# A change to a kernel

A Trainium2 kernel in raw Bass. Each change is traced through the code before it is run; then its result is given, and at the end why.

## The inputs

From the reference program:

~~~python
kernel_name = 'mk_adaln_d2_jaxref_r8_6b6791'
~~~

The reference program's inputs, by name, type and shape:

~~~text
L0_attn_x: float32 [1, 1024, 256]
L0_attn_wq: float32 [256, 2048]
L0_attn_bq: float32 [2048]
L0_attn_wkv: float32 [256, 1024]
L0_attn_bkv: float32 [1024]
L0_attn_wo: float32 [2048, 256]
L0_ffn_w_router: float32 [256, 128]
L0_ffn_w_gate: float32 [256, 1024]
L0_ffn_w_up: float32 [256, 1024]
L0_ffn_w_down: float32 [128, 256]
L0_ffn_amplitudes: float32 [128, 8, 2]
L0_ffn_expert_scale: float32 [128]
L0_ffn_shared_w_gate: float32 [256, 256]
L0_ffn_shared_w_up: float32 [256, 256]
L0_ffn_shared_w_down: float32 [256, 256]
L0_c: float32 [1, 256]
L0_wmod: float32 [256, 1536]
L1_attn_Wq: float32 [256, 256]
L1_attn_bq: float32 [256]
L1_attn_Wk: float32 [256, 256]
L1_attn_bk: float32 [256]
L1_attn_Wv: float32 [256, 256]
L1_attn_bv: float32 [256]
L1_attn_Wo: float32 [256, 256]
L1_attn_bo: float32 [256]
L1_ffn_gate_w: float32 [8, 256]
L1_ffn_gate_b: float32 [8]
L1_ffn_w1: bfloat16 [8, 176, 256]
L1_ffn_w2: bfloat16 [8, 256, 176]
L1_ffn_w3: bfloat16 [8, 176, 256]
L1_ffn_sw1: bfloat16 [176, 256]
L1_ffn_sw2: bfloat16 [256, 176]
L1_ffn_sw3: bfloat16 [176, 256]
L1_c: float32 [1, 256]
L1_wmod: float32 [256, 1536]
~~~

## The kernel

This version passes the check below. Parts that the changes do not touch are left out, as marked.

~~~python
from contextlib import ExitStack
import concourse.bass as bass
from concourse import mybir
P = 128
F32 = mybir.dt.float32
BF16 = mybir.dt.bfloat16
U32 = mybir.dt.uint32
ALU = mybir.AluOpType
ACT = mybir.ActivationFunctionType
AX = mybir.AxisListType
LN_EPS = 1e-5
TOP_EPS = 1e-8
GATE_FLOOR = 0.25
def build_program(nc, d, out):
    S, E = d["x"].shape
    NT = S // P
    KE = E // P
    HQ = d["wq"].shape[1] // P
    NG = d["wkv"].shape[1] // (2 * P)
    QPG = HQ // NG
# ... lines 21 to 25 left out
    INTER, NE = 176, 8
    HID = INTER * (NE + 1)
    KH = -(-HID // P)
# ... lines 29 to 31 left out
    with ExitStack() as ctx:
        def sb(name, shape, dt=F32):
            return ctx.enter_context(nc.sbuf_tensor(name, shape, dt))
        def sem(name):
            return ctx.enter_context(nc.semaphore(name))
        x = sb("x", [P, NT, E])
        hT = sb("hT", [P, KE, S])
# ... lines 39 to 48 left out
        tmp = sb("tmp", [P, 2, 512])
        gates = sb("gates", [P, 2, 2, E])
        modcol = sb("modcol", [P, 2, 8])
        ident = sb("ident", [P, P])
# ... lines 53 to 90 left out
        h_hl = slot(0, 1).bitcast(BF16).rearrange("p (w k n) -> p w k n", w=2, k=KE)
# ... lines 92 to 107 left out
        w1b = k_region[:, 0:HID].bitcast(BF16).rearrange("p (k n) -> p k n", k=KE)
        w3b = k_region[:, HID:2 * HID].bitcast(BF16).rearrange("p (k n) -> p k n", k=KE)
        w2b = v_region[:, 0:KH * E // 2].bitcast(BF16).rearrange("p (k n) -> p k n", k=KH)
        w1a_f = v_region[:, 1664:1664 + KE * 4 * E].rearrange("p (k n) -> p k n", k=KE)
        w1a = wo_region[:, 0:KE * 4 * E].bitcast(BF16).rearrange("p (w k n) -> p w k n", w=2, k=KE)
        b1a = wo_region[:, 2048:2048 + 4 * E]
        ropeC = wo_region[:, 3072:3072 + NT * D1].rearrange("p (t n) -> p t n", t=NT)
        ropeS = wo_region[:, 3200:3200 + NT * D1].rearrange("p (t n) -> p t n", t=NT)
        gwf = wo_region[:, 3328:3328 + KE * NE].rearrange("p (k n) -> p k n", k=KE)
        gbB = wo_region[:, 3344:3344 + NE]
        iota1 = wo_region[:, 3352:3352 + NE]
# ... lines 119 to 132 left out
        aT = pt_region[:, 2048:2048 + 512].bitcast(BF16).rearrange("p (b w n) -> p b w n", b=2, w=2)
        ytmp = pt_region[:, 2560:2816]
        gbo = pt_region[:, 2816:3072]
        hc = slot(1, 3)[:, 0:2 * HID].rearrange("p (b n) -> p b n", b=2)
        hcT = slot(3, 5)[:, 0:2 * KH * P].bitcast(BF16).rearrange("p (b w n) -> p b w n", b=2, w=2)
        th1 = slot(5, 6)[:, 0:704].rearrange("p (b n) -> p b n", b=2)
        a1 = slot(5, 6)[:, 704:1408].rearrange("p (b n) -> p b n", b=2)
        cw = slot(6, 7)[:, 0:NT * NE].rearrange("p (t n) -> p t n", t=NT)
        g_s = slot(6, 7)[:, 256:320]
        g_a = slot(6, 7)[:, 320:384]
# ... lines 143 to 145 left out
        g_x = slot(6, 7)[:, 576:640]
        g_i = slot(6, 7)[:, 640:704]
        g_u = slot(6, 7)[:, 704:768].bitcast(U32)
        g_r = slot(6, 7)[:, 768:832]
        psS = ctx.enter_context(nc.psum_tensor("psS", [P, 4, 512], F32))
        psT = ctx.enter_context(nc.psum_tensor("psT", [P, 2, 512], F32))
        psO = ctx.enter_context(nc.psum_tensor("psO", [P, 512], F32))
        psM = ctx.enter_context(nc.psum_tensor("psM", [P, 512], F32))
# ... lines 154 to 157 left out
        loaded = {n: sem("loaded_" + n) for n in names_loaded}
# ... lines 159 to 168 left out
        var_ready = sem("var_ready")
# ... lines 170 to 172 left out
        hT_ready = sem("hT_ready")
        hlo_ready = sem("hlo_ready")
# ... lines 175 to 221 left out
        prod2_ready = sem("prod2_ready")
        prod2_used = sem("prod2_used")
        qkr_ready = sem("qkr_ready")
        av_ready = sem("av_ready")
        shuffled = [sem(f"shuffled{t}") for t in range(NT)]
        a_T = sem("a_T")
        a_hi = sem("a_hi")
# ... lines 229 to 235 stand in the diff
        sq_ready = sem("sq_ready")
        chunk_ps = sem("chunk_ps")
        chunk_tanh = sem("chunk_tanh")
        chunk_used = sem("chunk_used")
        hc_T = sem("hc_T")
        hc_hi = sem("hc_hi")
        hc_lo = sem("hc_lo")
        moe_ps = sem("moe_ps")
        x_out = sem("x_out")
# ... lines 245 to 250 left out
        for u in range(NU):
            chunk_end.append((chunk_end[-1] if u else 0) + len(chunks(unit(u)[0])))
# ... lines 253 to 259 left out
        EXPERTS_LEFT = range(len([1 for n_ in range(NSTEP) if expert_steps(n_)]), NT + 2)
        def at(st_, first):
            i = (st_ - first) // HQ
            return i if st_ >= first and (st_ - first) % HQ == 0 and i < NT else None
        MOD = [(0, 0), (0, 1), (0, 2), (1, 0), (1, 1), (1, 2)]
        MOD_AT = [None] + [NKV + 4 + 5 * n_ for n_ in range(5)]
        WSPLIT = [(NT - 1) * HQ + 1 + 2 * n_ for n_ in range(6)]
# ... lines 267 to 272 stand in the diff
            sp.dma_start(cs[:, :], d["cs"]).then_inc(loaded["cs"], 16)
            xv = d["x"].rearrange("(t p) n -> p t n", p=P)
            wm = [d[f"wmod{n}"].rearrange("(k p) n -> p k n", p=P) for n in range(2)]
            sp.dma_start(wmod[:, 0, :, 0:2 * E], wm[0][:, :, 0:2 * E]).then_inc(loaded["wmod0a"], 16)
            sp.dma_start(x[:, 0:4, :], xv[:, 0:4, :]).then_inc(loaded["xa"], 16)
            sp.dma_start(ident[:, :], d["ident"]).then_inc(loaded["ident"], 16)
# ... lines 279 to 309 left out
            sp.dma_start(w1b, d["w1"].rearrange("(k p) n -> p k n", p=P)).then_inc(loaded["w1"], 16)
            sp.dma_start(w3b, d["w3"].rearrange("(k p) n -> p k n", p=P)).then_inc(loaded["w3"], 16)
            sp.wait_ge(pv, NGR)
            sp.dma_start(w1a_f, d["w1a"].rearrange("(k p) n -> p k n", p=P)).then_inc(loaded["w1a"], 16)
            full = HID // P
            sp.dma_start(w2b[:, 0:full, :], d["w2"][0:full * P, :].rearrange("(k p) n -> p k n", p=P)) \
                .then_inc(loaded["w2"], 16)
            sp.dma_start(w2b[0:HID - full * P, full, :], d["w2"][full * P:HID, :]).then_inc(loaded["w2"], 16)
            sp.wait_ge(wo_done, NT)
            sp.dma_start(b1a, d["b1a"].partition_broadcast(P)).then_inc(loaded["b1a"], 16)
            sp.dma_start(ropeC, d["ropeC"].rearrange("p (t n) -> p t n", t=NT)).then_inc(loaded["rope"], 16)
            sp.dma_start(ropeS, d["ropeS"].rearrange("p (t n) -> p t n", t=NT)).then_inc(loaded["rope"], 16)
            sp.dma_start(gwf, d["gw"].rearrange("(k p) n -> p k n", p=P)).then_inc(loaded["gw"], 16)
            sp.dma_start(gbB, d["gb"].partition_broadcast(P)).then_inc(loaded["gw"], 16)
            sp.dma_start(iota1, d["iota"][:, 0:NE].partition_broadcast(P)).then_inc(loaded["gw"], 16)
# ... lines 325 to 335 left out
            for t in range(NT):
                sp.wait_ge(x_out, t + 1)
# ... lines 338 to 340 left out
        def _(pool):
            g = nc.gpsimd
            n = [0]
            def link(ins):
                n[0] += 1
                ins.then_inc(po_chain, 1)
                pool.wait_ge(po_chain, n[0])
            link(g.memset(mhalf[:, :], -0.5))
            link(g.memset(half[:, :], 0.5))
            pool.wait_ge(var_ready, 1)
            g.tensor_tensor(rstd0[:, :], ve0[:, :], mhalf[:, :], ALU.pow).then_inc(rstd_ready, 1)
            def rstd_of(q):
                pool.wait_ge(var_ready, q - NT + 2)
                g.tensor_tensor(rstd[:, q % 2:q % 2 + 1], ve[:, q % 2:q % 2 + 1], mhalf[:, 0:1], ALU.pow) \
                    .then_inc(rstd_ready, 1)
            for u in range(NU):
# ... lines 357 to 359 left out
                g.tensor_tensor(probs[:, u % 4, 0:w], probs[:, u % 4, 0:w],
                                rinv[:, u % 4:u % 4 + 1].to_broadcast([P, w]), ALU.mult).then_inc(normed, 1)
# ... lines 362 to 364 left out
            def tree_sum(t):
# ... lines 366 to 371 left out
                g.tensor_tensor(mcat[:, b, 0:P], tree[:, 512:640], tree[:, 640:768], ALU.add).then_inc(basis_sum, 1)
            def weigh_values(t):
# ... lines 374 to 380 left out
                g.tensor_tensor(prod2[t % 2][:, 0:2048].rearrange("p (t h d) -> p t h d", t=H1, h=HPE),
                                eb[:, 0:HPE, :].rearrange("p h t -> p t h").unsqueeze(3)
                                .to_broadcast([P, H1, HPE, D1]),
                                vv.unsqueeze(2).to_broadcast([P, H1, HPE, D1]), ALU.mult).then_inc(prod2_ready, 1)
                hm = H1 - HPE - HDV
                g.tensor_tensor(prod2[t % 2][:, 2048:2048 + hm * 256].rearrange("p (h d t) -> p h d t", h=hm, d=D1),
                                eb[:, HPE:H1 - HDV, :].unsqueeze(2).to_broadcast([P, hm, D1, H1]),
                                vv.rearrange("p t d -> p d t").unsqueeze(1).to_broadcast([P, hm, D1, H1]),
                                ALU.mult).then_inc(prod2b_ready, 1)
            for t in range(NT + 2):
                if t == NT + 1:
                    weigh_values(0)
                if t >= 2:
                    rstd_of(2 * NT + t - 2)
                if t < NT:
# ... lines 396 to 407 stand in the diff
            act.wait_ge(loaded["cs"], 16)
            s.activation(cth[:, :], cs[:, :], ACT.Tanh, scale=0.5).then_inc(cond_tanh, 1)
            def norm_out(q, ps, layer, which, halves):
                i = q % NT
                act.wait_ge(xn_T, q + 1)
                for k in range(KE):
                    o = which * 4
                    sh = modcol[:, layer, o + k:o + k + 1]
                    sc_ = modcol[:, layer, o + 2 + k:o + 3 + k]
                    src = ps[:, k * P:(k + 1) * P]
                    s.activation(hT[:, k, i * P:(i + 1) * P], src, ACT.Identity, bias=sh, scale=sc_) \
                        .then_inc(hT_ready, 1)
                    if halves:
                        s.activation(h_hl[:, 0, k, i * P:(i + 1) * P], src, ACT.Identity, bias=sh, scale=sc_) \
                            .then_inc(hT_ready, 1)
            act.wait_ge(mod_done, 1)
            for i in range(NT):
                norm_out(i, psT[:, i % 2, :], 0, 0, False)
            for m in range(NKV):
# ... lines 427 to 431 left out
                else:
                    s.activation(v_hl[:, 0, a, :], tmp[:, m % 2, :], ACT.Copy).then_inc(tmp_used, 1)
            for c in range(4):
                act.wait_ge(wo_loaded[c], 16)
                s.activation(wo_hl[:, 0, 4 * c:4 * c + 4, :], wo_stage[:, c % 2, :, :], ACT.Copy).then_inc(wo_hi, 1)
            def weights_high(n_):
                if n_ < 4:
                    m, k = n_ // 2, n_ % 2
                    act.wait_ge(loaded["wgu"], 32)
                    s.activation(wgu[:, 0, m, k, :], wgu_f[:, m, k, :], ACT.Copy).then_inc(w_hi, 1)
                elif n_ == 4:
                    act.wait_ge(loaded["wsh"], 32)
                    s.activation(wsh[:, 0, :, :], wsh_f, ACT.Copy).then_inc(w_hi, 1)
                else:
                    act.wait_ge(loaded["wdn"], 32)
                    s.activation(wdn[:, 0, 0, :], wdn_f[:, 0, :], ACT.Copy).then_inc(w_hi, 1)
                    s.activation(wdn[:, 0, 1:3, :], wdn_f[:, 1:3, :], ACT.Copy, scale=0.5).then_inc(w_hi, 1)
            nh = [0]
            def attention(st_):
                G = (st_ - 11) // QPG
                if (st_ - 11) % QPG == 0 and 0 <= G < NGR:
# ... lines 453 to 455 left out
                    s.activation(oT[:, 0, (G % NG) * QPG:(G % NG + 1) * QPG, :],
                                 psO[:, :].rearrange("p (h n) -> p h n", h=QPG), ACT.Copy).then_inc(oT_hi, 1)
                if LAG <= st_ < NU + LAG:
                    u = st_ - LAG
                    i, h = unit(u)
                    G = u // QPG
# ... lines 462 to 490 left out
                if (i := at(st_, 33)) is not None:
                    act.wait_ge(coT_ps, i + 1)
                    s.activation(coeffT, psM[:, P:2 * P], ACT.Copy).then_inc(coT_ready, 1)
            def experts0(t):
                for j in range(3):
                    if j == 2:
                        if t >= 2:
                            norm_out(2 * NT + t - 2, psO[:, 256:512], 1, 0, True)
                        if 1 <= t <= NT:
                            b = (t - 1) % 2
                            act.wait_ge(mix_T, t)
                            s.activation(mcT[:, b, 0, :], psT[:, b, 0:384], ACT.Copy).then_inc(mix_hi, 1)
# ... lines 503 to 510 left out
                if 5 <= t < 5 + KE:
                    k = t - 5
                    act.wait_ge(loaded["w1a"], 16)
                    act.wait_ge(wo_done, NT)
                    s.activation(w1a[:, 0, k, :], w1a_f[:, k, :], ACT.Copy).then_inc(w_hi, 1)
# ... lines 516 to 525 left out
            for t in EXPERTS_LEFT:
                if t == NT + 1:
                    head_attention(0)
                    head_attention(1)
                experts0(t)
            for t in range(2, NT + 1):
# ... lines 532 to 542 stand in the diff
                w = 4 if c < 3 else 1
                act.wait_ge(hc_T, m + 1)
                if t >= 2 and c == 0:
                    act.wait_ge(moe_ps, t - 1)
# ... lines 547 to 580 stand in the diff
            n = [0]
            def link(ins):
                n[0] += 1
                ins.then_inc(ve_chain, 1)
                dve.wait_ge(ve_chain, n[0])
            def xn_of(q, mean, rs):
                dve.wait_ge(xn_T, q - 1) if q >= 2 else None
                v.tensor_scalar(xn[:, q % 2, :], x[:, q % NT, :], mean, rs, ALU.subtract, ALU.mult) \
                    .then_inc(xn_ready, 1)
            dve.wait_ge(cond_tanh, 1)
            link(v.scalar_tensor_tensor(out=cth[:, :], in0=cth[:, :], scalar=1.0, in1=cs[:, :],
                                        op0=ALU.add, op1=ALU.mult))
            link(v.tensor_scalar(cth[:, :], cth[:, :], 0.5, None, ALU.mult))
            v.tensor_copy(csB[:, :, :], cth[:, :].unsqueeze(2).to_broadcast([P, 4, P])).then_inc(cond_rows, 1)
# ... lines 595 to 598 left out
            v.tensor_scalar(ve0[:, :], mv[:, :, 1], LN_EPS, None, ALU.add).then_inc(var_ready, 1)
            def modulation_rows(j):
                layer, third = MOD[j]
                dve.wait_ge(mod_ps, j + 1)
                if third == 0:
                    v.tensor_copy(modrow, psO[:, :]).then_inc(mod_rows, 1)
                else:
                    a = 256 if third == 1 else 0
                    gt = 256 - a
                    v.tensor_copy(modrow[:, 0:256], psO[:, a:a + 256]).then_inc(mod_rows, 1)
# ... lines 609 to 615 left out
            def modulation_columns(j):
                layer, third = MOD[j]
                dve.wait_ge(mod_T, j + 1)
                cols = psM[:, :].rearrange("p (b n) -> p b n", n=P)[:, :, 0]
                if third == 0:
                    link(v.tensor_copy(modcol[:, layer, 0:2], cols[:, 0:2]))
                    v.tensor_scalar(modcol[:, layer, 2:4], cols[:, 2:4], 1.0, None, ALU.add).then_inc(mod_done, 1)
                elif third == 1:
                    v.tensor_copy(modcol[:, layer, 4:6], cols[:, 0:2]).then_inc(mod_done, 1)
                else:
                    v.tensor_scalar(modcol[:, layer, 6:8], cols[:, 0:2], 1.0, None, ALU.add).then_inc(mod_done, 1)
# ... lines 627 to 632 left out
            dve.wait_ge(loaded["ident"], 16)
# ... lines 634 to 645 left out
            for m in range(NKV):
# ... lines 647 to 657 left out
                else:
                    v.tensor_tensor(tmp[:, m % 2, :], bank, bvB[:, :], ALU.add).then_inc(tmp_ready, 1)
# ... lines 660 to 667 left out
            link(v.tensor_scalar(mixs[:, :], mixs[:, :], small[:, 18:19], small[:, 16:17], ALU.mult, ALU.mult))
            link(v.tensor_scalar(mixs[:, :], mixs[:, :], 0.5, None, ALU.mult))
            dve.wait_ge(loaded["bq"], 16)
            for m in range(NKV, len(proj)):
                kind, h, nn = proj[m]
                dve.wait_ge(proj_done, m + 1)
                v.scalar_tensor_tensor(out=qT[:, 4 * nn:4 * nn + 4, h, :],
                                       in0=psS[:, m % 4, :].rearrange("p (t n) -> p t n", t=4),
                                       scalar=bq[:, h:h + 1],
                                       in1=peT[:, nn * 512:(nn + 1) * 512].rearrange("p (t n) -> p t n", t=4),
                                       op0=ALU.add, op1=ALU.add).then_inc(q_ready, 1)
                if m == MOD_AT[1]:
                    dve.wait_ge(tmp_used, NKV)
                if m - 1 in MOD_AT:
                    modulation_rows(MOD_AT.index(m - 1))
                if m - 3 in MOD_AT:
                    modulation_columns(MOD_AT.index(m - 3))
                if h % 8 == 7:
                    c = (m - NKV) // 8
# ... lines 687 to 696 stand in the diff
                link(v.tensor_tensor(x[:, i, :], x[:, i, :], tmp[:, 0, 0:E], ALU.add))
                link(v.bn_stats(st[:, q % 2, :], x[:, i, :]))
                link(v.bn_aggr(mv2[:, q % 2, :], st[:, q % 2, :]))
                v.tensor_scalar(ve[:, q % 2:q % 2 + 1], mv2[:, q % 2, 1:2], LN_EPS, None, ALU.add) \
                    .then_inc(var_ready, 1)
            def xn_later(q):
                dve.wait_ge(rstd_ready, q - NT + 2)
                xn_of(q, mv2[:, q % 2, 0:1], rstd[:, q % 2:q % 2 + 1])
            def h_low(q):
                i = q % NT
                dve.wait_ge(hT_ready, 2 * NT + 4 * (q - NT + 1))
                v.tensor_tensor(h_hl[:, 1, :, i * P:(i + 1) * P], hT[:, :, i * P:(i + 1) * P],
                                h_hl[:, 0, :, i * P:(i + 1) * P], ALU.subtract).then_inc(hlo_ready, 1)
            def weights_low(n_):
                if n_ < 4:
                    m, k = n_ // 2, n_ % 2
                    dve.wait_ge(w_hi, n_ + 1)
                    v.tensor_tensor(wgu[:, 1, m, k, :], wgu_f[:, m, k, :], wgu[:, 0, m, k, :], ALU.subtract) \
                        .then_inc(w_lo, 1)
                elif n_ == 4:
                    dve.wait_ge(w_hi, 5)
                    v.tensor_tensor(wsh[:, 1, :, :], wsh_f, wsh[:, 0, :, :], ALU.subtract).then_inc(w_lo, 1)
                else:
                    dve.wait_ge(w_hi, 7)
                    v.tensor_tensor(wdn[:, 1, 0, :], wdn_f[:, 0, :], wdn[:, 0, 0, :], ALU.subtract).then_inc(w_lo, 1)
                    v.scalar_tensor_tensor(out=wdn[:, 1, 1:3, :], in0=wdn_f[:, 1:3, :], scalar=0.5,
                                           in1=wdn[:, 0, 1:3, :], op0=ALU.mult, op1=ALU.subtract).then_inc(w_lo, 1)
# ... lines 724 to 727 left out
            def attention(st_):
# ... lines 729 to 734 left out
                G = (st_ - 11) // QPG
                if (st_ - 11) % QPG == 0 and 0 <= G < NGR:
                    dve.wait_ge(oT_hi, G + 1)
                    hs = slice((G % NG) * QPG, (G % NG + 1) * QPG)
                    v.tensor_tensor(oT[:, 1, hs, :], psO[:, :].rearrange("p (h n) -> p h n", h=QPG),
                                    oT[:, 0, hs, :], ALU.subtract).then_inc(oT_lo, 1)
# ... lines 741 to 748 left out
                if LAG <= st_ < NU + LAG:
                    u = st_ - LAG
                    i, h = unit(u)
                    G = u // QPG
                    for c, k in chunks(i):
                        dve.wait_ge(pT_hi, nl[0] + 1)
                        dst = pT[:, G % 2, :, c:c + k, h % QPG, :]
# ... lines 756 to 831 left out
            def score_products(t):
# ... lines 833 to 858 left out
                v.tensor_tensor(prod1[:, b, :].rearrange("p (d h t) -> p d h t", d=D1, h=H1),
# ... lines 860 to 862 left out
                                .to_broadcast([P, D1, H1, H1]), ALU.mult).then_inc(prod1_ready, 1)
            def softmax_in(t):
                dve.wait_ge(s_sum, t + 1)
                ps = psT[:, t % 2, 0:256].rearrange("p (h t) -> p h t", h=H1)
# ... lines 867 to 883 left out
            def sum_last_heads(t):
# ... lines 885 to 888 left out
                v.tensor_reduce(avr, part2.rearrange("p h d t -> p (h d) t"), AX.X, ALU.add).then_inc(prod2_used, 1)
            def heads_out(t):
# ... lines 891 to 896 left out
                v.tensor_tensor(out4[:, HPE:, :], avr.rearrange("p (h d) -> p h d", h=H1 - HPE), rb[:, HPE:, :],
                                ALU.mult).then_inc(av_ready, 1)
                dve.wait_ge(av_ps, t + 1)
                v.tensor_tensor(out4[:, 0:HPE, :], (psO if b == 0 else psM)[:, 0:HPE * D1]
                                .rearrange("p (h d) -> p h d", h=HPE), rb[:, 0:HPE, :], ALU.mult).then_inc(av_ready, 1)
# ... lines 902 to 914 left out
                for t in expert_steps(st_):
                    experts0(t)
            for t in EXPERTS_LEFT:
                if t == NT + 1:
                    head_attention(0)
                    head_attention(1)
# ... lines 921 to 942 stand in the diff
                link(v.tensor_scalar(gx, gm, 0.0, None, ALU.is_equal))
                link(v.tensor_tensor(gm, gm, gx, ALU.add))
                link(v.reciprocal(gi, gm))
                dve.wait_ge(gexp, 2 * b + 2)
                link(v.tensor_tensor(gc, gc, gx, ALU.add))
                link(v.tensor_tensor(gc, gc, gb_, ALU.mult))
# ... lines 949 to 1035 stand in the diff
            def mm(out_, lhsT, rhs, start, stop):
                return te.matmul(out_, lhsT=lhsT, rhs=rhs, start=start, stop=stop)
            def three(out_, a_hi_, a_lo_, b_hi_, b_lo_, first, last):
                mm(out_, a_hi_, b_hi_, first, False)
                mm(out_, a_hi_, b_lo_, False, False)
                return mm(out_, a_lo_, b_hi_, False, last)
            def modulation_rows(j):
                layer, third = MOD[j]
                if j:
                    pe.wait_ge(mod_done, j)
                for k in range(KE):
                    ins = mm(psO[:, :], csB[:, 2 * layer + k, :], wmod[:, layer, k, third * 512:third * 512 + 512],
                             k == 0, k == KE - 1)
                ins.then_inc(mod_ps, 1)
            def modulation_columns(j):
                layer, third = MOD[j]
                pe.wait_ge(mod_rows, j + 1)
                for b in range(4 if third == 0 else 2):
                    ins = te.transpose(psM[:, b * P:(b + 1) * P], modrow[:, b * P:(b + 1) * P], ident[:, :])
                ins.then_inc(mod_T, 1)
            def norm_T(q, ps):
                pe.wait_ge(xn_ready, q + 1)
                for k in range(KE):
                    ins = te.transpose(ps[:, k * P:(k + 1) * P], xn[:, q % 2, k * P:(k + 1) * P], ident[:, :])
                ins.then_inc(xn_T, 1)
            def h_out(q):
                return 2 * NT + 4 * (q - NT + 1)
            pe.wait_ge(cond_rows, 1)
            pe.wait_ge(loaded["wmod0a"], 16)
            pe.wait_ge(loaded["ident"], 16)
            modulation_rows(0)
            modulation_columns(0)
            for i in range(NT):
                if i >= 2:
                    pe.wait_ge(hT_ready, 2 * (i - 1))
                norm_T(i, psT[:, i % 2, :])
            pe.wait_ge(loaded["wkv"], 16)
            for m in range(len(proj)):
# ... lines 1074 to 1081 left out
                if kind == "k":
                    pe.wait_ge(hT_ready, 2 * 4 * (b + 1))
                if kind == "v":
                    pe.wait_ge(hT_ready, 2 * (a + 1))
# ... lines 1086 to 1105 left out
            def attention(st_):
# ... lines 1107 to 1135 left out
                if 0 <= G < NGR:
# ... lines 1137 to 1143 left out
                    n_ = len(products)
# ... lines 1145 to 1178 left out
            def experts0(t):
                if t == 0:
                    pe.wait_ge(w_lo, 7)
                for j in range(3):
# ... lines 1183 to 1195 left out
                    if t < NT:
                        pe.wait_ge(hlo_ready, t + 1)
                        ts_ = slice(t * P, (t + 1) * P)
# ... lines 1199 to 1210 left out
                if 1 <= t <= NT:
# ... lines 1212 to 1214 left out
                    else:
                        pe.wait_ge(hT_ready, h_out(2 * NT + t - 2))
# ... lines 1217 to 1221 left out
            def qkv(t):
# ... lines 1223 to 1225 left out
                pe.wait_ge(hlo_ready, NT + t + 1)
                if t >= 2:
                    pe.wait_ge(qkv_read, t - 1)
                ts_ = slice(t * P, (t + 1) * P)
# ... lines 1230 to 1238 left out
            def head_attention(t):
                if t < NT:
# ... lines 1241 to 1245 left out
                    identity_sum(psT[:, t % 2, 0:H1 * H1], prod1[:, t % 2, :], H1 * H1).then_inc(s_sum, 1)
                if t + 2 < NT:
                    qkv(t + 2)
                if t >= 2:
                    i = t - 2
                    pe.wait_ge(prod2_ready, i + 1)
                    if i == 0:
                        pe.wait_ge(c_ready, NT)
                        pe.wait_ge(hT_ready, h_out(3 * NT - 1))
                    if i >= 2:
                        pe.wait_ge(av_ready, 2 * (i - 1))
                    identity_sum((psO if i % 2 == 0 else psM)[:, 0:HPE * D1], prod2[i % 2][:, 0:2048], HPE * D1) \
# ... lines 1258 to 1261 left out
                    experts0(t)
            for t in EXPERTS_LEFT:
                if t == NT + 1:
                    qkv(0)
                    qkv(1)
                    head_attention(0)
# ... lines 1268 to 1276 stand in the diff
                        pe.wait_ge(a_lo, t - 1)
                    for k in range(KE):
                        ins = te.transpose(psT[:, b, k * P:(k + 1) * P], mixed_rows[:, t, k * P:(k + 1) * P],
                                           ident[:, :])
                    ins.then_inc(a_T, 1)
# ... lines 1282 to 1350 stand in the diff
def kernel(**inputs):
    import numpy as np
    import concourse.bacc as bacc
    from concourse.bass_utils import run_bass_kernel_spmd
    a = {k: np.asarray(v) for k, v in inputs.items()}
    f32 = np.float32
    S, E, D = 1024, 256, 128
# ... lines 1358 to 1396 left out
~~~

## The check

Each version is built for the chip and then run in the instruction-level simulator with its race detector on. The run must end, and the outputs must be finite and agree with the reference within bounds. A version can fail by a data race, a semaphore race, a deadlock, NaN or inf, wrong values, a read of memory that it has not written, or a refusal by the build. The simulator fills memory that was never written with NaN and refuses most reads of bytes that still belong to an earlier tile.

## Change 1, to the kernel above

~~~diff
--- before.py
+++ after.py
@@ -229,7 +229,7 @@
         a_lo = sem("a_lo")
         o_ps = sem("o_ps")
         gate_ps = sem("gate_ps")
-        gate_read = sem("gate_read")
+        o_read = sem("o_read")
         gexp = sem("gexp")
         gabs = sem("gabs")
         sp_ready = sem("sp_ready")
@@ -267,6 +267,14 @@
         HPE = 8
         HDV = 2
         NCH = NE // 2 + 1
+        TAIL = [(w, None) for w in range(NT)]
+        for n_ in range((NT + 2) * NCH):
+            TAIL.append((n_ // NCH, n_ % NCH))
+            if n_ % 2 == 1 and n_ < 8:
+                TAIL.append((NT + n_ // 2, None))
+        RB = [(0, 2), (2, NT)]
+        TB = [(0, 2), (2, 4), (4, NT)]
+        HALFWAY, LATE = (1, 3), (1, 4)
         block = ctx.enter_context(nc.Block())
         @block.sync
         def _(sp):
@@ -396,12 +404,23 @@
                     tree_sum(t)
             for t in range(1, NT):
                 weigh_values(t)
-            for t in range(NT):
-                rstd_of(3 * NT + t)
-            for b in range(2):
-                pool.wait_ge(sp_ready, b + 1)
-                bs = slice(32 * b, 32 * b + 32)
+            def root(n_):
+                pool.wait_ge(sp_ready, 1 if n_ == 0 else 2)
+                bs = slice(NE * TB[n_][0], NE * TB[n_][1])
                 g.tensor_tensor(g_r[:, bs], g_c[:, bs], half[:, bs], ALU.pow).then_inc(sq_ready, 1)
+            for t in range(NT + 4):
+                if 2 <= t < NT + 2:
+                    rstd_of(3 * NT + t - 2)
+                if t >= 4:
+                    i = t - 4
+                    its = slice(i * P, (i + 1) * P)
+                    pool.wait_ge(hT_ready, 2 * NT + 4 * (2 * NT + i + 1))
+                    g.tensor_tensor(h_hl[:, 1, :, its], hT[:, :, its], h_hl[:, 0, :, its], ALU.subtract) \
+                        .then_inc(hlo_ready, 1)
+                if t == NT:
+                    root(0)
+            root(1)
+            root(2)
         @block.scalar
         def _(act):
             s = nc.scalar
@@ -532,11 +551,11 @@
                 head_attention(t)
             def router_exp(b):
                 act.wait_ge(gabs, 2 * b + 1)
-                bs = slice(32 * b, 32 * b + 32)
+                bs = slice(NE * RB[b][0], NE * RB[b][1])
                 s.activation(g_b[:, bs], g_a[:, bs], ACT.Exp, scale=-1.0).then_inc(gexp, 1)
             def router_ln(b):
                 act.wait_ge(gabs, 2 * b + 2)
-                bs = slice(32 * b, 32 * b + 32)
+                bs = slice(NE * RB[b][0], NE * RB[b][1])
                 s.activation(g_c[:, bs], g_a[:, bs], ACT.Ln).then_inc(gexp, 1)
             def hidden_high(t, c):
                 m = 4 * t + c
@@ -547,34 +566,34 @@
                 rows_ = P if c < 3 else HID - 12 * P
                 s.activation(hcT[0:rows_, t % 2, 0, c * 512:c * 512 + w * P],
                              psT[0:rows_, m % 2, 0:w * P], ACT.Copy).then_inc(hc_hi, 1)
-            for t in range(NT + 5):
-                if t < NT:
-                    act.wait_ge(a_T, t + 1)
-                    s.activation(aT[:, t % 2, 0, :], psT[:, t % 2, 0:E], ACT.Copy).then_inc(a_hi, 1)
-                if 3 <= t < NT + 3:
-                    norm_out(3 * NT + t - 3, psM[:, 256:512], 1, 1, True)
-                if t == NT + 1:
-                    router_exp(0)
-                if t == NT + 2:
-                    router_ln(0)
-            for t in range(NT + 1):
-                if t == 1:
-                    router_exp(1)
-                if t == 2:
-                    router_ln(1)
-                for j in range(NCH):
-                    if j >= 2 and t >= 1:
+            for t, j in TAIL:
+                if j is None:
+                    if t < NT:
+                        act.wait_ge(a_T, t + 1)
+                        s.activation(aT[:, t % 2, 0, :], psT[:, t % 2, 0:E], ACT.Copy).then_inc(a_hi, 1)
+                    if 3 <= t < NT + 3:
+                        norm_out(3 * NT + t - 3, psM[:, 256:512], 1, 1, True)
+                    if t == 5:
+                        router_exp(0)
+                    if t == 6:
+                        router_ln(0)
+                    if t == NT + 3:
+                        router_exp(1)
+                else:
+                    if j >= 2 and 1 <= t <= NT:
                         hidden_high(t - 1, j - 2)
                     if t < NT:
                         p = NCH * t + j
-                        w = 2 * INTER if j < 4 else INTER
+                        w = 2 * INTER if j < NCH - 1 else INTER
                         act.wait_ge(chunk_ps, p + 1)
                         if p >= 2:
                             act.wait_ge(chunk_used, p - 1)
                         s.activation(th1[:, p % 2, 0:w], psS[:, 2 * (p % 2), 0:w], ACT.Tanh, scale=0.5) \
                             .then_inc(chunk_tanh, 1)
-                if t >= 1:
-                    hidden_high(t - 1, 3)
+                    if (t, j) == HALFWAY:
+                        router_ln(1)
+                    if j == NCH - 1 and 1 <= t <= NT:
+                        hidden_high(t - 1, 3)
         @block.vector
         def _(dve):
             v = nc.vector
@@ -687,10 +706,15 @@
                     dve.wait_ge(wo_hi, c + 1)
                     v.tensor_tensor(wo_hl[:, 1, 4 * c:4 * c + 4, :], wo_stage[:, c % 2, :, :],
                                     wo_hl[:, 0, 4 * c:4 * c + 4, :], ALU.subtract).then_inc(wo_lo, 1)
-            def residual(q, ps, layer, which, ready, value, last=False):
+            def residual(q, ps, layer, which, ready, value, last=False, read=None):
                 i = q % NT
                 dve.wait_ge(ready, value)
-                link(v.tensor_tensor(tmp[:, 0, 0:E], ps, gates[:, layer, which, :], ALU.mult))
+                ins = v.tensor_tensor(tmp[:, 0, 0:E], ps, gates[:, layer, which, :], ALU.mult)
+                if read is None:
+                    link(ins)
+                else:
+                    ins.then_inc(read, 1)
+                    dve.wait_ge(read, value)
                 if last:
                     v.tensor_tensor(x[:, i, :], x[:, i, :], tmp[:, 0, 0:E], ALU.add).then_inc(x_out, 1)
                     return
@@ -921,22 +945,22 @@
                 experts0(t)
             for t in range(2, NT + 3):
                 head_attention(t)
-            def tiles(a, b):
-                return a[:, 32 * b:32 * b + 32].rearrange("p (t e) -> p t e", e=NE)
+            def tiles(a, t0, t1):
+                return a[:, NE * t0:NE * t1].rearrange("p (t e) -> p t e", e=NE)
             def router_abs(b):
-                bs = slice(32 * b, 32 * b + 32)
-                dve.wait_ge(gate_ps, 4 * (b + 1))
+                bs = slice(NE * RB[b][0], NE * RB[b][1])
+                dve.wait_ge(gate_ps, RB[b][1])
                 if b == 0:
                     dve.wait_ge(loaded["gw"], 48)
-                link(v.tensor_copy(g_s[:, bs], (psS[:, 0, 0:32] if b == 0 else psO[:, 0:32])))
+                link(v.tensor_copy(g_s[:, bs], psM[:, bs]))
                 v.scalar_tensor_tensor(out=g_a[:, bs], in0=g_s[:, bs], scalar=-1.0, in1=g_s[:, bs],
                                        op0=ALU.mult, op1=ALU.max).then_inc(gabs, 1)
             def router_one(b):
-                bs = slice(32 * b, 32 * b + 32)
+                bs = slice(NE * RB[b][0], NE * RB[b][1])
                 dve.wait_ge(gexp, 2 * b + 1)
                 v.tensor_scalar(g_a[:, bs], g_b[:, bs], 1.0, None, ALU.add).then_inc(gabs, 1)
             def router_softplus(b):
-                bs = slice(32 * b, 32 * b + 32)
+                bs = slice(NE * RB[b][0], NE * RB[b][1])
                 ga, gb_, gc, gm, gx, gi = (a[:, bs] for a in (g_a, g_b, g_c, g_m, g_x, g_i))
                 dve.wait_ge(gabs, 2 * b + 2)
                 link(v.tensor_scalar(gm, ga, -1.0, None, ALU.add))
@@ -949,87 +973,89 @@
                 link(v.tensor_tensor(gc, gc, gi, ALU.mult))
                 v.scalar_tensor_tensor(out=gc, in0=g_s[:, bs], scalar=0.0, in1=gc, op0=ALU.max, op1=ALU.add) \
                     .then_inc(sp_ready, 1)
-            def router_top2(b):
-                bs = slice(32 * b, 32 * b + 32)
-                dve.wait_ge(sq_ready, b + 1)
-                link(v.tensor_tensor(tiles(g_x, b), tiles(g_r, b), gbB.unsqueeze(1).to_broadcast([P, 4, NE]), ALU.add))
-                for t in range(4 * b, 4 * b + 4):
+            def router_top2(n_):
+                t0, t1 = TB[n_]
+                bs = slice(NE * t0, NE * t1)
+                dve.wait_ge(sq_ready, n_ + 1)
+                link(v.tensor_tensor(tiles(g_x, t0, t1), tiles(g_r, t0, t1),
+                                     gbB.unsqueeze(1).to_broadcast([P, t1 - t0, NE]), ALU.add))
+                for t in range(t0, t1):
                     e8 = slice(t * NE, (t + 1) * NE)
                     v.max(g_m[:, e8], g_x[:, e8]).then_inc(ve_chain, 1)
                     n[0] += 1
                 dve.wait_ge(ve_chain, n[0])
-                for t in range(4 * b, 4 * b + 4):
+                for t in range(t0, t1):
                     e8 = slice(t * NE, (t + 1) * NE)
                     v.max_index(g_u[:, e8], g_m[:, e8], g_x[:, e8]).then_inc(ve_chain, 1)
                     n[0] += 1
                 dve.wait_ge(ve_chain, n[0])
                 link(v.tensor_copy(g_i[:, bs], g_u[:, bs]))
                 for k, dst in enumerate((g_a, g_b)):
-                    link(v.tensor_tensor(tiles(dst, b), iota1.unsqueeze(1).to_broadcast([P, 4, NE]),
-                                         tiles(g_i, b)[:, :, k:k + 1].to_broadcast([P, 4, NE]), ALU.is_equal))
+                    link(v.tensor_tensor(tiles(dst, t0, t1), iota1.unsqueeze(1).to_broadcast([P, t1 - t0, NE]),
+                                         tiles(g_i, t0, t1)[:, :, k:k + 1].to_broadcast([P, t1 - t0, NE]),
+                                         ALU.is_equal))
                 link(v.tensor_tensor(g_a[:, bs], g_a[:, bs], g_b[:, bs], ALU.add))
-                link(v.scalar_tensor_tensor(out=cw[:, 4 * b:4 * b + 4, :], in0=tiles(g_r, b), scalar=0.5,
-                                            in1=tiles(g_a, b), op0=ALU.mult, op1=ALU.mult))
-            link(v.tensor_tensor(gbo, b1a[:, 3 * E:4 * E], gates[:, 1, 0, :], ALU.mult))
-            for t in range(NT + 5):
+                link(v.scalar_tensor_tensor(out=cw[:, t0:t1, :], in0=tiles(g_r, t0, t1), scalar=0.5,
+                                            in1=tiles(g_a, t0, t1), op0=ALU.mult, op1=ALU.mult))
+            def projection_step(t):
+                if 3 <= t < NT + 3:
+                    xn_later(3 * NT + t - 3)
                 if t < NT:
                     dve.wait_ge(a_hi, t + 1)
                     v.tensor_tensor(aT[:, t % 2, 1, :], psT[:, t % 2, 0:E], aT[:, t % 2, 0, :], ALU.subtract) \
                         .then_inc(a_lo, 1)
+                if t == 5:
+                    router_abs(0)
+                if t == 6:
+                    router_one(0)
                 if 2 <= t < NT + 2:
                     i = t - 2
-                    link(v.tensor_tensor(x[:, i, :], x[:, i, :], gbo, ALU.add))
-                    residual(3 * NT + i, psO[:, 0:E] if i % 2 == 0 else psS[:, 1, 0:E], 1, 0, o_ps, i + 1)
-                if 3 <= t < NT + 3:
-                    xn_later(3 * NT + t - 3)
-                if 4 <= t < NT + 4:
-                    h_low(3 * NT + t - 4)
-                if t == NT:
-                    router_abs(0)
-                if t == NT + 2:
-                    router_one(0)
+                    residual(3 * NT + i, psO[:, 0:E], 1, 0, o_ps, i + 1, read=o_read)
+                if t == 7:
+                    router_softplus(0)
                 if t == NT + 3:
-                    router_softplus(0)
-                if t == NT + 4:
-                    router_top2(0)
-            for t in range(NT + 2):
+                    router_abs(1)
+                    router_one(1)
+            def expert_step(t, j):
                 b = t % 2
-                if t == 0:
-                    router_abs(1)
-                if t == 2:
-                    router_one(1)
-                if t == 3:
+                if t < NT:
+                    p = NCH * t + j
+                    w = 2 * INTER if j < NCH - 1 else INTER
+                    dve.wait_ge(chunk_tanh, p + 1)
+                    link(v.scalar_tensor_tensor(out=a1[:, p % 2, 0:w], in0=th1[:, p % 2, 0:w], scalar=1.0,
+                                                in1=psS[:, 2 * (p % 2), 0:w], op0=ALU.add, op1=ALU.mult))
+                    if j == 0 and t in [t0 for t0, _ in TB]:
+                        router_top2([t0 for t0, _ in TB].index(t))
+                    if t >= 2 and j == 0:
+                        dve.wait_ge(hc_T, 4 * (t - 1))
+                    for m in range(w // INTER):
+                        e = 2 * j + m
+                        lo = m * INTER
+                        ins = v.scalar_tensor_tensor(
+                            out=hc[:, b, e * INTER:(e + 1) * INTER], in0=a1[:, p % 2, lo:lo + INTER],
+                            scalar=cw[:, t, e:e + 1] if e < NE else 0.5,
+                            in1=psS[:, 2 * (p % 2) + 1, lo:lo + INTER], op0=ALU.mult, op1=ALU.mult)
+                    ins.then_inc(chunk_used, 1)
+                if j == 1 and t >= 2:
+                    residual(t - 2, psO[:, 0:E], 1, 1, moe_ps, t - 1, last=True)
+                if j >= 1 and 1 <= t <= NT:
+                    c = j - 1
+                    m = 4 * (t - 1) + c
+                    w = 4 if c < 3 else 1
+                    rows_ = P if c < 3 else HID - 12 * P
+                    dve.wait_ge(hc_hi, m + 1)
+                    o = c * 512
+                    v.tensor_tensor(hcT[0:rows_, 1 - b, 1, o:o + w * P], psT[0:rows_, m % 2, 0:w * P],
+                                    hcT[0:rows_, 1 - b, 0, o:o + w * P], ALU.subtract).then_inc(hc_lo, 1)
+                if (t, j) == HALFWAY:
                     router_softplus(1)
-                if t == 4:
-                    router_top2(1)
-                for j in range(NCH):
-                    if t < NT:
-                        p = NCH * t + j
-                        w = 2 * INTER if j < NCH - 1 else INTER
-                        dve.wait_ge(chunk_tanh, p + 1)
-                        link(v.scalar_tensor_tensor(out=a1[:, p % 2, 0:w], in0=th1[:, p % 2, 0:w], scalar=1.0,
-                                                    in1=psS[:, 2 * (p % 2), 0:w], op0=ALU.add, op1=ALU.mult))
-                        if t >= 2 and j == 0:
-                            dve.wait_ge(hc_T, 4 * (t - 1))
-                        for m in range(w // INTER):
-                            e = 2 * j + m
-                            lo = m * INTER
-                            ins = v.scalar_tensor_tensor(
-                                out=hc[:, b, e * INTER:(e + 1) * INTER], in0=a1[:, p % 2, lo:lo + INTER],
-                                scalar=cw[:, t, e:e + 1] if e < NE else 0.5,
-                                in1=psS[:, 2 * (p % 2) + 1, lo:lo + INTER], op0=ALU.mult, op1=ALU.mult)
-                        ins.then_inc(chunk_used, 1)
-                    if j == 1 and t >= 2:
-                        residual(t - 2, psO[:, 0:E], 1, 1, moe_ps, t - 1, last=True)
-                    if j >= 1 and 1 <= t <= NT:
-                        c = j - 1
-                        m = 4 * (t - 1) + c
-                        w = 4 if c < 3 else 1
-                        rows_ = P if c < 3 else HID - 12 * P
-                        dve.wait_ge(hc_hi, m + 1)
-                        o = c * 512
-                        v.tensor_tensor(hcT[0:rows_, 1 - b, 1, o:o + w * P], psT[0:rows_, m % 2, 0:w * P],
-                                        hcT[0:rows_, 1 - b, 0, o:o + w * P], ALU.subtract).then_inc(hc_lo, 1)
+            link(v.tensor_tensor(gbo, b1a[:, 3 * E:4 * E], gates[:, 1, 0, :], ALU.mult))
+            link(v.tensor_tensor(x[:, :, :], x[:, :, :], gbo.unsqueeze(1).to_broadcast([P, NT, E]), ALU.add))
+            for t, j in TAIL:
+                if j is None:
+                    projection_step(t)
+                else:
+                    expert_step(t, j)
         @block.tensor
         def _(pe):
             te = nc.tensor
@@ -1268,9 +1294,7 @@
                 experts0(t)
             for t in range(1, NT + 2):
                 head_attention(t)
-            pe.wait_ge(loaded["mixed"], 32)
-            pe.wait_ge(loaded["gw"], 48)
-            for t in range(NT + 4):
+            def projection_step(t):
                 if t < NT:
                     b = t % 2
                     if t >= 2:
@@ -1282,69 +1306,74 @@
                 if 1 <= t <= NT:
                     i = t - 1
                     pe.wait_ge(a_lo, i + 1)
-                    if i >= 2:
-                        pe.wait_ge(var_ready, 2 * NT + i)
+                    if i >= 1:
+                        pe.wait_ge(o_read, i)
                     for k in range(KE):
                         ks = slice(k * P, (k + 1) * P)
-                        ins = three(psO[:, 0:E] if i % 2 == 0 else psS[:, 1, 0:E], aT[:, i % 2, 0, ks],
-                                    aT[:, i % 2, 1, ks], w1a[:, 0, k, 3 * E:4 * E], w1a[:, 1, k, 3 * E:4 * E],
-                                    k == 0, k == KE - 1)
+                        ins = three(psO[:, 0:E], aT[:, i % 2, 0, ks], aT[:, i % 2, 1, ks], w1a[:, 0, k, 3 * E:4 * E],
+                                    w1a[:, 1, k, 3 * E:4 * E], k == 0, k == KE - 1)
                     ins.then_inc(o_ps, 1)
-                if 3 <= t < NT + 3:
-                    if t >= 4:
-                        pe.wait_ge(hT_ready, h_out(3 * NT + t - 4))
-                    norm_T(3 * NT + t - 3, psM[:, 256:512])
                 if 4 <= t < NT + 4:
                     i = t - 4
                     pe.wait_ge(hT_ready, h_out(3 * NT + i))
-                    if i == 4:
-                        pe.wait_ge(var_ready, 2 * NT + 2 + 6)
                     for k in range(KE):
-                        ins = mm((psS[:, 0, :] if i < 4 else psO)[:, (i % 4) * NE:(i % 4 + 1) * NE],
-                                 hT[:, k, i * P:(i + 1) * P], gwf[:, k, :], k == 0, k == KE - 1)
+                        ins = mm(psM[:, i * NE:(i + 1) * NE], hT[:, k, i * P:(i + 1) * P], gwf[:, k, :],
+                                 k == 0, k == KE - 1)
                     ins.then_inc(gate_ps, 1)
-            for n_, m in (("w1", 16), ("w3", 16), ("w2", 32)):
-                pe.wait_ge(loaded[n_], m)
-            pe.wait_ge(gabs, 1)
-            pe.wait_ge(var_ready, 3 * NT + 1)
-            for t in range(NT + 2):
-                for j in range(NCH):
-                    if t < NT:
-                        pe.wait_ge(hlo_ready, 2 * NT + t + 1)
-                        ts_ = slice(t * P, (t + 1) * P)
-                        p = NCH * t + j
-                        w = 2 * INTER if j < NCH - 1 else INTER
-                        if p >= 2:
-                            pe.wait_ge(chunk_used, p - 1)
-                        for m, wt in enumerate((w1b, w3b)):
-                            for k in range(KE):
-                                wcol = wt[:, k, 2 * INTER * j:2 * INTER * j + w]
-                                mm(psS[:, 2 * (p % 2) + m, 0:w], h_hl[:, 0, k, ts_], wcol, k == 0, False)
-                                ins = mm(psS[:, 2 * (p % 2) + m, 0:w], h_hl[:, 1, k, ts_], wcol, False, k == KE - 1)
-                        ins.then_inc(chunk_ps, 1)
-                    if j == 0 and t >= 2:
-                        i = t - 2
-                        pe.wait_ge(hc_lo, 4 * (i + 1))
-                        pe.wait_ge(gabs, 3)
-                        if i >= 1:
-                            pe.wait_ge(x_out, i)
-                        for e in range(KH):
-                            w = min(P, HID - e * P)
-                            for w_ in range(2):
-                                ins = mm(psO[:, 0:E], hcT[0:w, i % 2, w_, e * P:(e + 1) * P], w2b[0:w, e, :],
-                                         e == 0 and w_ == 0, e == KH - 1 and w_ == 1)
-                        ins.then_inc(moe_ps, 1)
-                    if j >= 1 and 1 <= t <= NT:
-                        i, c = t - 1, j - 1
-                        m = 4 * i + c
-                        pe.wait_ge(chunk_used, NCH * t)
-                        if m >= 2:
-                            pe.wait_ge(hc_lo, m - 1)
-                        for e in range(4 * c, min(4 * c + 4, KH)):
-                            w = min(P, HID - e * P)
-                            ins = te.transpose(psT[0:w, m % 2, (e % 4) * P:(e % 4 + 1) * P],
-                                               hc[:, i % 2, e * P:e * P + w], ident[:, :])
-                        ins.then_inc(hc_T, 1)
+                if 3 <= t < NT + 3:
+                    if t == 3 + RB[0][1]:
+                        pe.wait_ge(gabs, 1)
+                    norm_T(3 * NT + t - 3, psM[:, 256:512])
+            def expert_step(t, j):
+                if t < NT:
+                    if (t, j) == (0, 0):
+                        for n_, m in (("w1", 16), ("w3", 16), ("w2", 32)):
+                            pe.wait_ge(loaded[n_], m)
+                    pe.wait_ge(hlo_ready, 2 * NT + t + 1)
+                    ts_ = slice(t * P, (t + 1) * P)
+                    p = NCH * t + j
+                    w = 2 * INTER if j < NCH - 1 else INTER
+                    if p >= 2:
+                        pe.wait_ge(chunk_used, p - 1)
+                    for m, wt in enumerate((w1b, w3b)):
+                        for k in range(KE):
+                            wcol = wt[:, k, 2 * INTER * j:2 * INTER * j + w]
+                            mm(psS[:, 2 * (p % 2) + m, 0:w], h_hl[:, 0, k, ts_], wcol, k == 0, False)
+                            ins = mm(psS[:, 2 * (p % 2) + m, 0:w], h_hl[:, 1, k, ts_], wcol, False, k == KE - 1)
+                    ins.then_inc(chunk_ps, 1)
+                if j == 0 and t >= 2:
+                    i = t - 2
+                    pe.wait_ge(hc_lo, 4 * (i + 1))
+                    if i == 0:
+                        pe.wait_ge(o_read, NT)
+                    else:
+                        pe.wait_ge(x_out, i)
+                    for e in range(KH):
+                        w = min(P, HID - e * P)
+                        for w_ in range(2):
+                            ins = mm(psO[:, 0:E], hcT[0:w, i % 2, w_, e * P:(e + 1) * P], w2b[0:w, e, :],
+                                     e == 0 and w_ == 0, e == KH - 1 and w_ == 1)
+                    ins.then_inc(moe_ps, 1)
+                if j >= 1 and 1 <= t <= NT:
+                    i, c = t - 1, j - 1
+                    m = 4 * i + c
+                    pe.wait_ge(chunk_used, NCH * t)
+                    if m == 0:
+                        pe.wait_ge(a_lo, NT)
+                    if m >= 2:
+                        pe.wait_ge(hc_lo, m - 1)
+                    for e in range(4 * c, min(4 * c + 4, KH)):
+                        w = min(P, HID - e * P)
+                        ins = te.transpose(psT[0:w, m % 2, (e % 4) * P:(e % 4 + 1) * P],
+                                           hc[:, i % 2, e * P:e * P + w], ident[:, :])
+                    ins.then_inc(hc_T, 1)
+            pe.wait_ge(loaded["mixed"], 32)
+            pe.wait_ge(loaded["gw"], 48)
+            for t, j in TAIL:
+                if j is None:
+                    projection_step(t)
+                else:
+                    expert_step(t, j)
 _INS = ["x", "cs", "wmod0", "wmod1", "wq", "bq", "wkv", "bk", "bv", "wo", "peT", "ident", "mask", "iota",
         "wr", "wg", "wu", "wd", "swg", "swu", "swd", "amp", "escale", "w1a", "b1a", "ropeC", "ropeS",
         "gw", "gb", "w1", "w3", "w2"]
~~~

### Trace

1. The diff, hunk by hunk.
 - Semaphores: `gate_read` becomes `o_read`.
 - Constants: `TAIL` (one merged schedule), `RB = [(0, 2), (2, NT)]`, `TB`, `HALFWAY`, and `LATE`, which nothing printed uses.
 - Pool: `rstd_of(3*NT+..)`, the low half of `h_hl` (moved from Vector, `hlo_ready`), and `root(0..2)` on `g_c`/`g_r` with `sp_ready`/`sq_ready`.
 - Scalar: `router_exp`/`router_ln` slices follow `RB`; both loops become one walk over `TAIL`.
 - Vector `residual`: optional `read` semaphore on the product that reads PSUM.
 - Vector router: logits read from `psM[:, bs]`, slices from `RB` and `TB`; loops split into `projection_step` and `expert_step`; `gbo` added to all of `x` at once.
 - Tensor: o product always in `psO[:, 0:E]` behind `o_read`; gate logits in `psM[:, i*NE:(i+1)*NE]`; a `gabs` wait before one `norm_T`; loops follow `TAIL`.

2. `TAIL` by hand, NT = 8, NCH = 5. First come projection steps 0 to 7. Then (0,0), (0,1), P8, (0,2), (0,3), P9, (0,4), (1,0), P10, (1,1), (1,2), P11, (1,3), (1,4), (2,0), and so on to (9,4). Steps 0 to 7 run back to back on each engine, so a stall there is met before any expert work.

3. New operands and ranges. `gbo.unsqueeze(1).to_broadcast([P, NT, E])` matches `x` of [P, 8, 256]. The Pool subtract touches `hT` and `h_hl`, both SBUF, so the rule in the Trainium skill's PSUM page that GpSimd cannot touch PSUM is kept. Gate columns reach 64 in `psM`, below column 256 where the normalised transposes lie. These are legal.

4. Does the Pool write of `h_hl` low tile 0 run over bytes the array still reads for `qkv`? It waits `hT_ready` for 16 + 4*17 = 84. Scalar reaches that only in `norm_out(24)`, behind `xn_T` 25, which Tensor raises at projection step 3, after every `qkv`. Matmuls complete in program order (the Trainium skill, TensorE page), so the low write is ordered.

5. `psM` sharing in steps 3 and 4. `norm_T(24)` writes columns 256 to 511 at step 3. Gate 0 at step 4 waits `h_out(24)` = 84, by which point Scalar has finished reading the transposed tile. `norm_T(25)` follows gate 0 on the same engine. No other reader of the bank is active there.

6. `psO` is now used for every tile. Tensor step t handles i = t-1 and has `pe.wait_ge(o_read, i)` for i >= 1. Vector step t handles i = t-2 in `residual(..., o_ps, i + 1, read=o_read)`, whose first instruction reads `psO` and increments `o_read`. First trips:
 - Tensor step 1: i = 0, no wait, `o_ps` 1.
 - Tensor step 2: i = 1, waits `o_read` 1. Vector step 2 runs residual 0 on `o_ps` 1 and gives `o_read` 1.
 - Tensor step 3: i = 2, waits `o_read` 2, given by Vector step 3.
 - Tensor step 4: i = 3, waits `o_read` 3, given by Vector step 4. Then gate 0 gives `gate_ps` 1, then `norm_T(25)`.
 So the o product of Tensor step t depends on the residual inside Vector step t. The bank reuse is safe; the dependency is one step tighter than with two banks.

7. Does the tighter dependency meet anything inside Vector step t ahead of its residual? The order in Vector's `projection_step` is `xn_later`, the `a_lo` subtract, `if t == 5: router_abs(0)`, `if t == 6: router_one(0)`, then the residual. `router_abs(0)` begins with `dve.wait_ge(gate_ps, RB[b][1])`, that is `gate_ps` >= 2.

8. Who raises `gate_ps` to 2? Tensor increments it once per tile, after the `k` loop, in `if 4 <= t < NT + 4` with i = t-4. Step 4 gives 1 and step 5 gives 2. Within Tensor step 5 the order is:
 - the `a_T` transposes for tile 5, waiting `a_lo` 4 (met);
 - o product i = 4, waiting `a_lo` 5 (met at Vector step 4) and `o_read` 4;
 - gate 1, giving `gate_ps` 2;
 - `gabs` 1, then `norm_T(26)`.

9. Value of `o_read` at that point. Vector steps 2, 3 and 4 ran residuals 0, 1 and 2, so it is 3. The fourth increment is residual 3, in Vector step 5, after `router_abs(0)`. Thus Vector waits for `gate_ps` 2 before residual 3, while Tensor waits for `o_read` 4 before gate 1. Each needs the instruction behind the other's wait.

10. Can another engine or an earlier increment open it? The printed increments of `o_read` come only from `residual` with `read=o_read`, and that semaphore is new in this diff. `gate_ps` is raised at one printed place, one per tile. The removed code waited 4 for four tiles, which agrees with no hidden extra counts. Neither Pool nor Scalar touches either semaphore in the printed lines.

11. Do both engines really arrive there? Vector step 5: `xn_later(26)` needs rstd 26, produced at Pool step 4 from the variance of Vector step 4, and `xn_T` 25 from Tensor step 3. Its `a_lo` subtract needs `a_hi` 6, from Scalar step 5, which needs the `a_T` 6 that Tensor step 5 raises before it blocks. Scalar step 4's `norm_out(25)` needs `xn_T` 26, raised at Tensor step 4. All are met, so Vector reaches `router_abs(0)`, and Tensor reaches the `o_read` wait. Pool then stalls in `rstd_of(27)`, for residual 3's variance, and Scalar stalls in `norm_out(26)`, for `xn_T` 27.

12. Is the old order a counter-example? It alternated `psO` and `psS` bank 1 and waited only on older variances (`2*NT + i` for i >= 2, two tiles back), and its `router_abs(0)` stood after the residual at step 8. Both facts changed here, so its passing gives no support.

13. Remaining places, briefly. Pool's `root(0)` at its step 8 needs `router_softplus(0)` from Vector step 7, which is never reached. `router_softplus(1)` and `router_ln(1)` at `HALFWAY`, and `router_top2(1)` at (2,0), also lie beyond the stall. The `psS` and `psT` handovers in `expert_step` come later still.

14. Weighing. The cycle at projection step 5 does not depend on timing: two in-order streams each hold the increment the other awaits. No race or stale read was found before it. The forecast is a hang, with Vector waiting on `gate_ps` >= 2 at value 1 and Tensor on `o_read` >= 4 at value 3.

Verdict before the run: it deadlocks (chance of passing: 3 in 100).

### Result

The version deadlocked.

~~~text
DeadlockException: Deadlock detected!
simulate(): machine quiescent with 49 timeline(s) still parked — deadlock:
  core 0 I-127: parked on SemWait { wait: SyncWait { sync_type: semaphore, id: 224, ant_name: Some("x_out"), wait_mode: sem_ge_imm, wait_value: Some(1), wait_reg: None }, receive_overhead_ns: 0 }
  core 0 I-1890: parked on SemWait { wait: SyncWait { sync_type: semaphore, id: 145, ant_name: Some("xn_T"), wait_mode: sem_ge_imm, wait_value: Some(27), wait_reg: None }, receive_overhead_ns: 8 }
  core 0 I-4456: parked on SemWait { wait: SyncWait { sync_type: semaphore, id: 211, ant_name: Some("gate_ps"), wait_mode: sem_ge_imm, wait_value: Some(2), wait_reg: None }, receive_overhead_ns: 11 }
[cut]
~~~

## Trying a fix

Step 9 found it: I-4456 is `router_abs(0)` at `gate_ps` 2, ahead of residual 3; I-1890 (`xn_T` 27) and I-127 (`x_out` 1) follow; the cut hides Tensor. Same slip: `root(0)` behind `rstd_of(30)`, and `router_exp(1)` before the `hc_hi` 2 that Vector (1,2) awaits.

~~~diff
--- before.py
+++ after.py
@@ -418,5 +418,5 @@
                     g.tensor_tensor(h_hl[:, 1, :, its], hT[:, :, its], h_hl[:, 0, :, its], ALU.subtract) \
                         .then_inc(hlo_ready, 1)
-                if t == NT:
+                if t == NT - 1:
                     root(0)
             root(1)
@@ -578,6 +578,4 @@
                     if t == 6:
                         router_ln(0)
-                    if t == NT + 3:
-                        router_exp(1)
                 else:
                     if j >= 2 and 1 <= t <= NT:
@@ -592,4 +590,5 @@
                             .then_inc(chunk_tanh, 1)
                     if (t, j) == HALFWAY:
+                        router_exp(1)
                         router_ln(1)
                     if j == NCH - 1 and 1 <= t <= NT:
@@ -1005,6 +1004,4 @@
                     v.tensor_tensor(aT[:, t % 2, 1, :], psT[:, t % 2, 0:E], aT[:, t % 2, 0, :], ALU.subtract) \
                         .then_inc(a_lo, 1)
-                if t == 5:
-                    router_abs(0)
                 if t == 6:
                     router_one(0)
@@ -1012,4 +1009,6 @@
                     i = t - 2
                     residual(3 * NT + i, psO[:, 0:E], 1, 0, o_ps, i + 1, read=o_read)
+                if t == 5:
+                    router_abs(0)
                 if t == 7:
                     router_softplus(0)
~~~

Residual 3 now gives `o_read` 4 before Vector asks for `gate_ps` 2. `root(0)` at Pool step 7 needs only Vector step 7, so `router_top2(0)` at (0,0) no longer waits for Vector step 8. Scalar gives `hc_hi` 2 at (1,3) before `router_exp(1)`, which frees Vector for step 11. Counts and operands stay the same. The walk through (9,4) closes; a race over left-out region aliases, now reached earlier, is the remaining risk. Chance of passing: 84 in 100.

The patched version passed the check.

The pass confirms that the five edits together end the hang; none was tried alone, and the patched version was not run on a chip. The patch cures the fault and keeps the merged schedule. Vector's step 11, in `router_one(1)`, now waits for Scalar's (1,3). "needs only Vector step 7" leaves unnamed the `hT_ready` 96 wait of Pool step 7, but Vector step 7 itself already needs Scalar step 6, which gives that count. No further place needs mending.

## Why change 1 failed

The deciding rule comes from the code: a wait holds back everything after it in that engine's stream, so an increment behind it cannot open a wait on which it depends. Before the change, the o product needed no count from the same step's residual, and `router_top2(0)` stood behind all the residuals of that loop. A chip would hang too; the Trainium skill's "Debugging Trainium Hangs" lists unsatisfiable semaphore waits as a cause.

The trace in hindsight. Steps 7 to 9 decided it, and step 11's Scalar stall matches the message. Steps 7, 8, 9 and 11 hold.

Step 13 stopped short on `root(0)`. Pool reaches it at t = 8 only after `rstd_of(30)`, which waits `var_ready` 24 from Vector's step 8. In `TAIL` that step follows (0,0), where `router_top2(0)` waits `sq_ready` 1 from `root(0)`. This second cycle lies behind the first and no run showed it alone. The patched version lacks it, since `t == NT - 1` puts `root(0)` after `rstd_of(29)`.

Step 13 is also false where it says that the `psS` and `psT` handovers in `expert_step` "come later still" than `HALFWAY`: they begin before it, `psS` from (0,0) and `psT` from (1,1). A third cycle lay there, also not shown by a run: Vector's (1,2) waited on `hidden_high(0, 1)`, which Scalar issues at (1,3), behind `router_exp(1)` in its step 11; that waits `gabs` 3 from `router_abs(1)` in Vector's step 11, behind (1,2). The patched version moves `router_exp(1)` to (1,3), behind that `hidden_high`. Step 4 leaned partly on left-out `qkv` lines; the pass agrees with it but does not test it alone.

To carry over. When a schedule is merged or reordered, or a buffer goes from two banks to one, list for each step every wait and the increments standing behind it on its own engine, and check that no chain of such waits, over two engines or more and Pool included, closes on itself.
